# A change to a kernel

A Trainium2 kernel in raw Bass. Each change is traced through the code before it is run; then its result is given, and at the end why.

## The inputs

The reference program's inputs, by name, type and shape:

~~~text
x: float32 [2, 256, 64, 64]
L0_conv_gn_weight: float32 [256]
L0_conv_gn_bias: float32 [256]
L0_conv_qkv_weight: float32 [768, 256]
L0_conv_qkv_bias: float32 [768]
L0_conv_proj_weight: float32 [256, 256]
L0_conv_proj_bias: float32 [256]
L1_conv_gamma0: float32 [256]
L1_conv_beta0: float32 [256]
L1_conv_w0: float32 [256, 256, 3, 3]
L1_conv_gamma1: float32 [256]
L1_conv_beta1: float32 [256]
L1_conv_w1: float32 [256, 256, 3, 3]
~~~

## The kernel

This version passes the check below. Parts that the changes do not touch are left out, as marked.

~~~python
from contextlib import ExitStack
import numpy as np
import concourse.bass as bass
from concourse import mybir
ALU = mybir.AluOpType
ACT = mybir.ActivationFunctionType
F32 = mybir.dt.float32
F16 = mybir.dt.float16
AX = mybir.AxisListType
RMAX = bass.bass_isa.ReduceOp.max
P = 128
B, C, H, W = 2, 256, 64, 64
CB = C // P
HEADS = 4
HD = C // HEADS
GROUPS = 32
N = H * W
TB = 512
NB = N // TB
KT = N // P
QT = TB // P
UNITS = QT * NB
PBUF = 6
TAPS = 9
PW = W + 2
CR = 2 * TB // W
CT = CR * W
BLOCKS = H // CR
EPS = 1e-5
GN_EPS = BN_EPS = EPS
SHIFT = 32768.0
RANGE = 4096.0
GN_MAX = float(np.sqrt(C // GROUPS * N))
BN_MAX = float(np.sqrt(B * N))
GW, GB, QKVB, PB, BN0, BN1 = 0, 2, 4, 10, 12, 16
NPAR = 20
IDENT, GAVG, MASK = 0, P, 2 * P
NCONST = 2 * P + TB
# ... lines 39 to 54 stand in the diff
SUMS_AT = 2
def halves_until(it, kt):
    return it * len(DVE_HALVES) + sum(t <= kt for t in DVE_HALVES)
class Shared:
    pass
def build(nc, x, qkv_t, proj_t, w0_t, w1_t, par_d, const_d, out):
    x1_d = nc.dram_tensor("x1_scratch", (B, CB, P, N), F32, kind="Internal").ap()
    with ExitStack() as top:
        def sem(name):
            return top.enter_context(nc.semaphore(name))
        def sb(stack, name, shape, dt=F32):
            return stack.enter_context(nc.sbuf_tensor(name, shape, dt))
        ps = top.enter_context(nc.psum_tensor("ps", [P, 8, TB], F32))
        ps_s = ps[:, 0:4, :].rearrange("p (s h) n -> p s h n", s=2)
        ps_max = ps[:, 4:6, :]
        ps_o = ps[:, 6, :]
        ps_misc = ps[:, 7, :]
        par = sb(top, "par", [P, NPAR])
        const = sb(top, "const", [P, NCONST])
        signs0 = sb(top, "signs0", [P, CB, TAPS, C], F16)
        wf = sb(top, "wf", [P, TAPS * C])
        wsum = sb(top, "wsum", [P, 2, CB])
        y_tile = sb(top, "y_tile", [P, 2, CB, TB])
        proj_w = sb(top, "proj_w", [P, CB, C])
        ones = sb(top, "ones", [P, P])
        gn_a = sb(top, "gn_a", [P, B * CB])
        gn_b = sb(top, "gn_b", [P, B * CB])
# ... lines 82 to 84 left out
        qk_bias = sb(top, "qk_bias", [P, 4])
        proj_bias = sb(top, "proj_bias", [P, CB])
        bn_st = sb(top, "bn_st", [P, CB, B * NB, 6])
        xt = sb(top, "xt", [P, 2, CB, TB])
# ... lines 89 to 92 left out
        proj_ready = sem("proj_ready")
# ... lines 94 to 96 left out
        g.ps, g.ps_s, g.ps_max, g.ps_o, g.ps_misc, g.par, g.const = ps, ps_s, ps_max, ps_o, ps_misc, par, const
        g.signs0, g.wf, g.wsum, g.y_tile = signs0, wf, wsum, y_tile
        g.y_out, g.w_staged, g.wf_in, g.sign_done, g.wsum_ready = y_out, w_staged, wf_in, sign_done, wsum_ready
        g.proj_w, g.ones, g.gn_a, g.gn_b, g.bound, g.fscale = proj_w, ones, gn_a, gn_b, bound, fscale
        g.exp_scale, g.qk_bias, g.proj_bias, g.bn_st, g.xt = exp_scale, qk_bias, proj_bias, bn_st, xt
        g.x_used, g.x_in, g.pv_done, g.proj_ready = x_used, x_in, pv_done, proj_ready
        with ExitStack() as first:
            g.own = [slice(0, HD), slice(HD, P)]
            g.shift = sb(first, "shift", [P, P], F16)
            g.m_rows = sb(first, "m_rows", [P, 2, TB], F16)
            g.wst = sb(first, "wst", [P, CB, 3, P])
            g.y32 = sb(first, "y32", [P, 2, 2, TB])
            g.xn = sb(first, "xn", [P, 2, CB, TB])
            g.xn_in = [sem("xn_in0"), sem("xn_in1")]
# ... lines 111 to 113 left out
def sign_weights(nc, act, g, signs, layer, c):
    act.wait_ge(g.wf_in, 16 * (c + (layer * CB + 1)))
    nc.scalar.activation(signs[:, bass.ds(c, 1)].rearrange("p c t o -> p (c t o)"), g.wf[:],
                         ACT.Sign).then_inc(g.sign_done, 1)
    act.wait_ge(g.sign_done, c + (layer * CB + 1))
    nc.scalar.activation(g.wf[:], g.wf[:], ACT.Abs,
                         accum_out=g.wsum[:, layer, bass.ds(c, 1)]).then_inc(g.wsum_ready, 1)
def prologue(nc, x, qkv_t, proj_t, w0_t, par_d, const_d, g):
    par, const, ones = g.par, g.const, g.ones
    with ExitStack() as ctx:
        def sem(name):
            return ctx.enter_context(nc.semaphore(name))
        def sb(name, shape, dt=F32):
            return ctx.enter_context(nc.sbuf_tensor(name, shape, dt))
# ... lines 128 to 152 left out
        block = ctx.enter_context(nc.Block())
        @block.sync
        def _(sp):
            for i in range(B * CB):
                sp.dma_start(xf[:, i, :], x[i // CB, i % CB]).then_inc(xf_in[i], 16)
            for s in range(2):
                sp.dma_start(g.xn[:, s], x[0, :, :, s * TB:(s + 1) * TB].rearrange("c p n -> p c n")).then_inc(
                    g.xn_in[s], 16)
            sp.dma_start(g.wst[:].rearrange("p c j o -> p (c j o)"), qkv_t[0]).then_inc(g.w_staged, 16)
            sp.dma_start(g.wf[:], w0_t[0]).then_inc(g.wf_in, 16)
        @block.scalar
        def _(act):
# ... lines 165 to 174 left out
            nc.scalar.activation(spare[:], std[:], ACT.Exp, scale=-1.0)
        @block.gpsimd
        def _(pool):
# ... lines 178 to 182 left out
            for h in range(2):
                s0 = g.own[h].start
                nc.gpsimd.memset(g.shift[s0:s0 + QT, :], SHIFT).then_inc(pool_set, 1)
# ... lines 186 to 188 left out
        @block.tensor
        def _(pe):
            mm = nc.tensor.matmul
            pe.wait_ge(wq_abs_ready, 1)
            pe.wait_ge(xnb_ready, 1)
            for j in range(2):
                for hp in range(2):
                    for c in range(CB):
                        mm(g.ps_misc[:, 2 * j + hp:2 * j + hp + 1], wq_abs[:, hp, c, j, :], xnb[:, c:c + 1],
                           start=(c == 0), stop=(c == CB - 1))
            pe.wait_ge(proj_in, 16)
            for m in range(CB):
                for c in range(CB):
                    last = mm(g.ps_misc[:, 4 + m:5 + m], g.proj_w[:, c, m * P:(m + 1) * P],
# ... lines 203 to 206 left out
            mm(g.ps[:, 1, 0:2 * B * CB], const[:, GAVG:GAVG + P], mv[:].rearrange("p a b -> p (a b)"),
               start=True, stop=True).then_inc(gmean_mm, 1)
            pe.wait_ge(dev_ready, 1)
            mm(g.ps[:, 2, 0:B * CB], const[:, GAVG:GAVG + P], dev[:], start=True, stop=True).then_inc(gdev_mm, 1)
            pe.sem_inc(g.pv_done, 1)
            pe.sem_inc(g.proj_ready, 4)
        @block.vector
        def _(dve):
# ... lines 215 to 227 left out
            def stats(i):
                dve.wait_ge(xf_in[i], 16)
                for n in range(NB):
                    last = v.bn_stats(gn_st[:, i, n, :], xf[:, i, n * TB:(n + 1) * TB])
# ... lines 232 to 237 left out
            step(v.tensor_tensor(qkb[:], g.ps_misc[:, 0:4], apar[:, QKVB:QKVB + 4], ALU.add))
            step(v.tensor_tensor(g.proj_bias[:], g.ps_misc[:, 4:6], par[:, PB:PB + 2], ALU.add))
            step(v.tensor_reduce(loc[:, 0:2], qkb[:].rearrange("p (j h) -> p j h", j=2), AX.X, ALU.max))
            v.tensor_reduce(loc[:, 2:4], cbound[:], AX.X, ALU.max).then_inc(loc_ready, 1)
# ... lines 242 to 251 left out
            step(v.tensor_scalar(g.qk_bias[:, 0:2], par[:, QKVB:QKVB + 2], g.fscale[:, 0:1], None, ALU.mult))
            step(v.tensor_scalar(g.qk_bias[:, 2:4], par[:, QKVB + 2:QKVB + 4], g.fscale[:, 1:2], None, ALU.mult))
            dve.wait_ge(gdev_mm, 1)
            v.scalar_tensor_tensor(out=var[:], in0=g.ps[:, 2, 0:B * CB], scalar=GN_EPS, in1=mvg[:, :, 1],
                                   op0=ALU.add, op1=ALU.add).then_inc(var_ready, 1)
            dve.wait_ge(std_ready, 1)
            step(v.reciprocal(var[:], std[:]))
            for b in range(B):
                s = slice(b * CB, (b + 1) * CB)
                step(v.tensor_tensor(g.gn_a[:, s], var[:, s], par[:, GW:GW + 2], ALU.mult))
                step(v.tensor_tensor(tmp[:, s], mvg[:, s, 0], g.gn_a[:, s], ALU.mult))
                step(v.tensor_tensor(g.gn_b[:, s], par[:, GB:GB + 2], tmp[:, s], ALU.subtract))
            dve.sem_inc(g.x_used, 2)
def attention(nc, x, qkv_t, w0_t, x1_d, g):
    xt, y32, wst, x1t = g.xt, g.y32, g.wst, g.y_tile
    own, xn, shift, m_rows = g.own, g.xn, g.shift, g.m_rows
    ident = g.const[:, IDENT:IDENT + P]
    mask = g.const[0:QT, MASK:MASK + TB].rearrange("p (a n) -> p a n", a=QT)
    with ExitStack() as ctx:
        def sem(name):
            return ctx.enter_context(nc.semaphore(name))
        def sb(name, shape, dt=F32):
            return ctx.enter_context(nc.sbuf_tensor(name, shape, dt))
        k_hi, k_lo, q_hi, q_lo = (sb(n, [P, N], F16) for n in ("k_hi", "k_lo", "q_hi", "q_lo"))
        vals = sb("vals", [P, KT, P])
        prob = sb("prob", [P, PBUF, 2 * TB])
        acc_pool = sb("acc_pool", [P, 2, 2 * TB])
# ... lines 279 to 287 stand in the diff
        acc_dve = g.ps_misc
        xn_ready = sem("xn_ready")
        xn_begun = sem("xn_begun")
        y_ready = sem("y_ready")
        hi_ready = sem("hi_ready")
        qlo_done, klo_done = sem("qlo_done"), sem("klo_done")
        v_copied = sem("v_copied")
        s_ready = sem("s_ready")
        exp_done = sem("exp_done")
        dve_add, pool_add = sem("dve_add"), sem("pool_add")
        tot_ready = sem("tot_ready")
        sum_ready = sem("sum_ready")
        o_copied = sem("o_copied")
        half_copied = sem("half_copied")
        rec_ready = sem("rec_ready")
        norm_done = sem("norm_done")
        mx_ready, mx_used = sem("mx_ready"), sem("mx_used")
        m_max_done = sem("m_max_done")
        m_neg_ready = sem("m_neg_ready")
        m_rows_ready = sem("m_rows_ready")
# ... lines 308 to 314 stand in the diff
            return bass.ds(i * n, n)
        @block.sync
        def _(sp):
            def load(src, b, n, s, used):
                sp.wait_ge(g.x_used, used)
                sp.dma_start(xt[:, s], src[b, :, :, cols(n)].rearrange("c p n -> p c n")).then_inc(g.x_in[s], 16)
            def store(b, n, s):
                sp.wait_ge(x1_ready, (b * NB + n + 3) * CB)
                sp.dma_start(x1_d[b, :, :, cols(n)].rearrange("c p n -> p c n"), x1t[:, s]).then_inc(g.y_out[s], 16)
            for b in range(B):
                before = b * PER_BATCH
                for hp in range(2):
                    pair = b * 2 + hp
                    with sp.Fori(1, NB // 2) as n2:
                        for s in range(2):
                            load(x, b, n2 * 2 + s, s, n2 * 2 + (before + hp * (NB - 2) + s - 1))
                    if pair < B * 2 - 1:
                        sp.wait_ge(g.proj_ready, 4 + (pair + 1) * (3 * NB))
                        sp.dma_start(wst[:].rearrange("p c j o -> p (c j o)"),
                                     qkv_t[1 - hp]).then_inc(g.w_staged, 16)
                        for s in range(2):
                            sp.dma_start(xn[:, s], x[(pair + 1) // 2, :, :, s * TB:(s + 1) * TB].rearrange(
                                "c p n -> p c n")).then_inc(g.xn_in[s], 16)
                before += 2 * (NB - 2)
                for s in range(2):
                    load(x, b, s, s, 1 + s + before)
                with sp.Fori(1, NB // 2) as n2:
                    for s in range(2):
                        load(x, b, n2 * 2 + s, s, n2 * 2 + (before + 1 + s))
                        store(b, (n2 - 1) * 2 + s, s)
                if b < B - 1:
                    sp.wait_ge(g.wsum_ready, b + 1)
                    sp.dma_start(g.wf[:], w0_t[b + 1]).then_inc(g.wf_in, 16)
                for s in range(2):
                    store(b, NB - 2 + s, s)
        @block.gpsimd
        def _(pool):
            def split(b, hp, n2, s):
                pn = (b * 2 + hp) * NB + n2 * 2 + s
                pool.wait_ge(g.pv_done, 1 + (b * 2 + hp) * (NB * KT))
                pool.wait_ge(hi_ready, pn * 2 + 1)
                nc.gpsimd.tensor_tensor(q_lo[:, cols(n2 * 2 + s)], y32[:, s, 0], q_hi[:, cols(n2 * 2 + s)],
                                        ALU.subtract).then_inc(qlo_done, 1)
            def split_k(b, hp, n2, s):
                pn = (b * 2 + hp) * NB + n2 * 2 + s
                pool.wait_ge(hi_ready, pn * 2 + 2)
                nc.gpsimd.tensor_tensor(k_lo[:, cols(n2 * 2 + s)], y32[:, s, 1], k_hi[:, cols(n2 * 2 + s)],
                                        ALU.subtract).then_inc(klo_done, 1)
            def normalize_input(b, hp, n2, s):
                pn = (b * 2 + hp) * NB + n2 * 2 + s
                pool.wait_ge(g.x_in[s], b * (8 * PER_BATCH) + hp * (8 * (NB - 2)) + n2 * 16)
                pool.wait_ge(g.proj_ready, 1 + pn * 3)
                pool.wait_ge(qlo_done, 1 + pn)
# ... lines 368 to 374 stand in the diff
                pool.sem_inc(g.x_used, 1)
            def sums(it):
                acc = acc_pool[:, it % 2]
                for kt in range(KT):
                    n = it * KT + kt
                    pool.wait_ge(exp_done, n + 1)
                    tile = prob[:, n % PBUF]
                    if kt == 0:
                        if it >= 2:
                            pool.wait_ge(sum_ready, it - 1)
                        nc.gpsimd.tensor_copy(acc, tile).then_inc(pool_add, 1)
                        continue
                    pool.wait_ge(pool_add, n)
                    part = slice(TB, 2 * TB) if kt in DVE_HALVES else slice(0, 2 * TB)
                    nc.gpsimd.tensor_tensor(acc[:, part], acc[:, part], tile[:, part], ALU.add).then_inc(pool_add, 1)
                pool.wait_ge(pool_add, (it + 1) * KT)
                pool.wait_ge(half_copied, it + 1)
                nc.gpsimd.tensor_tensor(acc[:, 0:TB], acc[:, 0:TB], half_sum[:], ALU.add).then_inc(tot_ready, 1)
            pool.sem_inc(qlo_done, 2)
            pool.sem_inc(klo_done, 2)
            for b in range(B):
                for hp in range(2):
                    pair = b * 2 + hp
                    for n2 in range(NB // 2 - 1):
                        for s in range(2):
                            split(b, hp, n2, s)
                            pool.wait_ge(xn_ready, (pair * NB + 2) * CB)
                            normalize_input(b, hp, n2 + 1, s)
                            split_k(b, hp, n2, s)
                    for s in range(2):
                        split(b, hp, NB // 2 - 1, s)
                        split_k(b, hp, NB // 2 - 1, s)
                    for qb in range(NB):
                        sums(pair * NB + qb)
        @block.scalar
        def _(act):
            def project(b, hp, n2, s):
                pn = (b * 2 + hp) * NB + n2 * 2 + s
                for j in range(2):
# ... lines 414 to 424 stand in the diff
                    act.wait_ge(s_ready, n + 1)
                    if n >= PBUF:
                        old = n - PBUF
                        act.wait_ge(g.pv_done, 1 + (old + 1))
                        act.wait_ge(pool_add, old + 1)
                        if old % KT in DVE_HALVES:
                            act.wait_ge(dve_add, halves_until(old // KT, old % KT))
# ... lines 432 to 441 stand in the diff
                if it:
                    act.wait_ge(tot_ready, it)
                nc.scalar.activation(half_sum[:], acc_dve, ACT.Copy).then_inc(half_copied, 1)
            def copy_output(it):
# ... lines 446 to 472 stand in the diff
        def _(pe):
            mm = nc.tensor.matmul
            def project(b, hp, n2, s, maxima):
                it0 = (b * 2 + hp) * NB
                pn = it0 + n2 * 2 + s
                pe.wait_ge(g.w_staged, 16 * (b * 2 + hp + 1))
                pe.wait_ge(xn_ready, (pn + 1) * CB)
# ... lines 480 to 492 stand in the diff
                for t in range(QT):
# ... lines 494 to 526 stand in the diff
                pe.wait_ge(tot_ready, it + 1)
                for h in range(2):
                    last = mm(g.ps_misc[own[h], :], g.ones[:, 0:HD], acc_pool[:, it % 2, h * TB:(h + 1) * TB],
                              start=True, stop=True)
                last.then_inc(sum_ready, 1)
            def values(n):
                pe.wait_ge(exp_done, n + 1)
                kt = n % KT
                for h in range(2):
                    last = mm(g.ps_o[own[h], :], vals[:, kt, own[h]], prob[:, n % PBUF, h * TB:(h + 1) * TB],
                              start=(kt == 0), stop=(kt == KT - 1))
                last.then_inc(g.pv_done, 1)
            def scores(it, qb, kt, first):
                if kt >= 2 or not first:
                    pe.wait_ge(exp_done, it * KT + (kt - 1))
                keys = slice(kt * P, (kt + 1) * P)
                for k, q in ((k_hi, q_hi), (k_lo, q_hi), (k_hi, q_lo)):
                    for h in range(2):
                        mm(g.ps_s[:, kt % 2, h], k[own[h], keys], q[own[h], cols(qb)], start=(k is k_hi and q is q_hi),
                           stop=False)
                if kt == 0:
                    pe.wait_ge(m_rows_done, (it + 1) * 2)
                for h in range(2):
                    last = mm(g.ps_s[:, kt % 2, h], shift[own[h]], m_rows[own[h], qb % 2], start=False, stop=True)
# ... lines 551 to 564 stand in the diff
                    if group or not first:
                        for old in (kt - 2, kt - 1):
# ... lines 567 to 573 stand in the diff
            def output_projection(b, n2, s, later):
                pe.wait_ge(norm_done, b * (2 * NB * NP) + (2 * NB - later + 1) * NP)
                pe.wait_ge(x1_ready, (b * NB + n2 * 2 + s + 1) * CB)
                for m in range(CB):
                    for c in range(CB):
                        last = mm(g.ps_s[:, s, m], g.proj_w[:, c, m * P:(m + 1) * P],
                                  o_all[:, c, cols(n2 * 2 + s)], start=(c == 0), stop=(c == CB - 1))
                last.then_inc(out_ready, 1)
            for b in range(0, B):
# ... lines 583 to 605 stand in the diff
        def _(dve):
            v = nc.vector
            dve.sem_inc(v_copied, 2)
            dve.sem_inc(norm_done, NP)
            dve.sem_inc(mx_used, 1)
            dve.sem_inc(x1_ready, 2 * CB)
# ... lines 612 to 640 stand in the diff
            def write_max_rows(it, slot):
                dve.wait_ge(m_rows_ready, it + 1)
# ... lines 643 to 649 stand in the diff
                    dve.wait_ge(sum_ready, it + 1)
                c = slice(part * PS, (part + 1) * PS)
                v.reciprocal(g.ps_misc[:, c], g.ps_misc[:, c]).then_inc(rec_ready, 1)
            def normalize(it, part):
                if part == 0:
                    dve.wait_ge(o_copied, it + 2)
                hp, qb = it // NB % 2, it % NB
                c = slice(part * PS, (part + 1) * PS)
                dve.wait_ge(rec_ready, it * NP + (part + 1))
                v.tensor_tensor(o_all[:, hp, qb * TB + part * PS:qb * TB + (part + 1) * PS], o_raw[:, c],
                                g.ps_misc[:, c], ALU.mult).then_inc(norm_done, 1)
            def divide(it, part):
                if part:
                    normalize(it, part - 1)
                invert(it, part)
                if part == NP - 1:
                    normalize(it, part)
            def add_half(it, kt):
                if kt not in DVE_HALVES:
                    return
                done = halves_until(it, kt)
                dve.wait_ge(exp_done, it * KT + (kt + 1))
                tile = prob[:, (it * KT + kt) % PBUF, 0:TB]
                if kt == DVE_HALVES[0]:
                    if it % NB:
                        dve.wait_ge(norm_done, (it + 1) * NP)
                    v.tensor_copy(acc_dve, tile).then_inc(dve_add, 1)
                else:
                    dve.wait_ge(dve_add, done - 1)
# ... lines 679 to 703 stand in the diff
                dve.wait_ge(g.x_in[s], b * (8 * PER_BATCH) + 16 * (NB - 2) + (n2 + 1) * 16)
                dve.wait_ge(g.y_out[s], 16 * (b * (NB // 2) + n2 + 1))
                dve.wait_ge(x1_used, (nn + 1) * CB)
                for m in range(CB):
                    v.scalar_tensor_tensor(out=x1t[:, s, m], in0=g.ps_s[:, s, m],
                                           scalar=g.proj_bias[:, m:m + 1], in1=xt[:, s, m],
                                           op0=ALU.add, op1=ALU.add).then_inc(x1_ready, 1)
                dve.wait_ge(x1_ready, (nn + 3) * CB)
                dve.sem_inc(g.x_used, 1)
            def statistics(b, n2, s):
                nn = b * NB + n2 * 2 + s
                for m in range(CB):
                    v.bn_stats(g.bn_st[:, m, nn, :],
                               x1t[:, s, m]).then_inc(x1_used, 1)
# ... lines 718 to 736 stand in the diff
    with ExitStack() as ctx:
        def sem(name):
            return ctx.enter_context(nc.semaphore(name))
        def sb(name, shape, dt=F32):
            return ctx.enter_context(nc.sbuf_tensor(name, shape, dt))
        rows = sb("rows", [P, 2, CB, CR + 2, W])
        comb = sb("comb", [P, CB, 4, CR // 2, W])
        parts = sb("parts", [P, 2, CB, 2, 4, CR // 2, PW], F16)
        hid = sb("hid", [P, CB, B, N])
        signs1 = sb("signs1", [P, CB, TAPS, C], F16)
        wmid = sb("wmid", [P, 2, CB, 2, 3, C], F16)
        half1 = sb("half1", [P, CB, TB])
        mid = sb("mid", [P, CB, 2, TB])
        cs = sb("cs", [P, 2, 4])
        wmean = sb("wmean", [P, 1])
        bmv = sb("bmv", [P, CB, 2])
        bvar = sb("bvar", [P, CB])
        bstd = sb("bstd", [P, CB])
        brs = sb("brs", [P, CB])
        btmp = sb("btmp", [P, CB])
        bn_a = sb("bn_a", [P, 2, CB])
        bn_b = sb("bn_b", [P, 2, CB])
        signs = (g.signs0, signs1)
        res = [t[:].rearrange("p a c n -> p (a c n)").rearrange("p (m n) -> p m n", m=CB) for t in (g.xt, g.y_tile)]
# ... lines 761 to 777 left out
        block = ctx.enter_context(nc.Block())
        def where(k):
            b, q = k // BLOCKS % B, k % BLOCKS
            return b, q, max(q * CR - 1, 0), min((q + 1) * CR + 1, H)
        def slot_rows(k):
            b, q, first, end = where(k)
            return slice(first - (q * CR - 1), end - (q * CR - 1))
        @block.sync
        def _(sp):
            def load_rows(k):
                b, q, first, end = where(k)
                if k >= 2:
                    sp.wait_ge(comb_done, (k - 1) * CB * 4)
                for c in range(CB):
                    sp.dma_start(rows[:, k % 2, c, slot_rows(k), :].rearrange("p r w -> p (r w)"),
                                 x1_d[b, c, :, first * W:end * W]).then_inc(rows_in[k % 2][c], 16)
# ... lines 794 to 796 left out
            def load_residual(k):
                b, q, _, _ = where(k)
# ... lines 799 to 809 left out
            for k in range(B * BLOCKS):
                b, q, _, _ = where(k)
# ... lines 812 to 819 left out
        @block.gpsimd
        def _(pool):
# ... lines 822 to 835 left out
            for k in range(B * BLOCKS):
                b, q, _, _ = where(k)
# ... lines 838 to 842 left out
        @block.scalar
        def _(act):
            def relu(l, k, blocks=range(CB)):
                b, q, first, end = where(k)
                dst = rows[:, k % 2, :, slot_rows(k), :]
                for c in blocks:
# ... lines 849 to 852 left out
                    src = dst[:, c] if l == 0 else hid[:, c, b, first * W:end * W].rearrange("p (r w) -> p r w", w=W)
                    nc.scalar.activation(dst[:, c], src, ACT.Relu, bias=bn_b[:, l, c:c + 1],
                                         scale=bn_a[:, l, c:c + 1]).then_inc(relu_done, 1)
            def split_hi(k, blocks=range(CB)):
                if k >= 2:
                    act.wait_ge(conv_ready, (k - 1) * CB)
                for c in blocks:
                    for pos in range(4):
                        act.wait_ge(comb_done, (k * CB + c) * 4 + pos + 1)
                        nc.scalar.activation(parts[:, k % 2, c, 0, pos, :, 1:W + 1], comb[:, c, pos],
                                             ACT.Copy).then_inc(hi_done, 1)
            def half(l, k):
                for m in range(CB):
                    act.wait_ge(conv_ready, k * CB + m + 1)
                    act.wait_ge(mid_done, k * CB + m + 1)
                    nc.scalar.activation(half1[:, m], g.ps[:, 4 * m + 1, :], ACT.Copy,
                                         scale=cs[:, l, 1:2]).then_inc(half_done, 1)
# ... lines 870 to 888 left out
        @block.tensor
# ... lines 890 to 924 left out
        @block.vector
        def _(dve):
# ... lines 927 to 956 left out
            def combine(k):
                first = k % (B * BLOCKS) == 0
                b, q, _, _ = where(k)
# ... lines 960 to 966 left out
                for c in range(CB):
# ... lines 968 to 971 left out
                    for pos, (i, j, op) in enumerate(((0, 2, ALU.subtract), (1, 2, ALU.add), (2, 1, ALU.subtract),
                                                      (1, 3, ALU.subtract))):
                        v.tensor_tensor(comb[:, c, pos], r[i], r[j], op).then_inc(comb_done, 1)
                        if first and pos:
                            lo_part(k, c, pos - 1)
                    for pos in range(3 if first else 0, 4):
                        lo_part(k, c, pos)
            def evacuate(l, k):
                b, q, _, _ = where(k)
                for m in range(CB):
# ... lines 982 to 984 left out
                    for i in range(2):
                        last = v.scalar_tensor_tensor(out=mid[:, m, i], in0=g.ps[:, 4 * m + 2, :],
# ... lines 987 to 990 left out
                    for i in range(2):
                        last = v.scalar_tensor_tensor(out=dst[:, i], in0=prod[:, 3 * i],
                                                      scalar=cs[:, l, 3 * i:3 * i + 1],
                                                      in1=mid[:, m, i].rearrange("p (r w) -> p r w", w=W),
# ... lines 995 to 997 left out
                    if l == 0:
                        for j in range(2):
                            n = q * 2 + j
                            v.bn_stats(g.bn_st[:, m, b * NB + n, :],
                                       hid[:, m, b, n * TB:(n + 1) * TB]).then_inc(stats_done, 1)
# ... lines 1003 to 1015 left out
def constants():
# ... lines 1017 to 1020 left out
    for t in range(QT):
# ... lines 1022 to 1046 left out
~~~

## The check

Each version is built for the chip and then run in the instruction-level simulator with its race detector on. The run must end, and the outputs must be finite and agree with the reference within bounds. A version can fail by a data race, a semaphore race, a deadlock, NaN or inf, wrong values, a read of memory that it has not written, or a refusal by the build. The simulator fills memory that was never written with NaN and refuses most reads of bytes that still belong to an earlier tile. The race detector takes semaphore waits and drains, with what follows from them, as order. Queue order serves between TensorE's matmuls and transposes, except in the row-tile case below; on another engine it does not order a compute instruction's write after an earlier compute instruction's read, whatever the distance. It also counts as data races, when nothing orders them, two engines on one PSUM bank and 32-partition quadrant, reads included; two matmuls from different row tiles of one tiling mode into one bank and quadrant; and two Pool instructions in which different Q7 cores both read or both write the same 16 partitions, the cores being counted from each operand's start partition. A wait on an engine's compute instruction covers its earlier compute instructions. Most reads of SBUF or PSUM bytes last written under another tensor's name are refused, padding included.

## Change 1, to the kernel above

~~~diff
--- before.py
+++ after.py
@@ -39,16 +39,30 @@
 BLOCKS_A = 2 * B * NB
 PER_BATCH = 2 * (NB - 2) + NB
 GROUPS_A = KT // 2
-MID_AT = (6, 11)
+LEAD = 2
 ROWS_AT = GROUPS_A - 1
-def units_of(group):
-    if group >= ROWS_AT:
-        return [], [], []
-    first = 2 * group + sum(m < group for m in MID_AT)
-    if group in MID_AT:
-        return [first], [first + 1], [first + 2]
-    return [], [first], [first + 1]
-DVE_HALVES = [kt for kt in range(11, KT - 2) if kt not in (15, 20, 25)]
+NEGATE_AT = GROUPS_A - 1 - LEAD
+def units_of(qb, group):
+    at = [(qb + 1) * UNITS + 2 * (group + LEAD) + i for i in range(2)]
+    return [(a // UNITS, a % UNITS) for a in at if a < NB * UNITS]
+def units_beside(kb):
+    own = [(0, t * NB + kb - 1) for t in range(QT)]
+    return own, [(1, kb - (NB - 2 * LEAD))] if kb >= NB - 2 * LEAD else []
+def unit_places():
+    order = []
+    for kb in range(1, NB):
+        own, early = units_beside(kb)
+        order += early + own
+    order += units_beside(NB)[0]
+    for qb in range(NB):
+        for group in range(GROUPS_A):
+            order += units_of(qb, group)
+    return {unit: i for i, unit in enumerate(order)}
+PLACE = unit_places()
+PAIR_UNITS = NB * UNITS
+assert len(PLACE) == PAIR_UNITS
+DVE_HALVES = list(range(11, 27))
+HALF_AT = 29
 DIVIDE_AT = {(4, 0): 0, (4, 1): 1, (5, 0): 2, (5, 1): 3}
 NP = len(DIVIDE_AT)
 PS = TB // NP
@@ -279,9 +293,7 @@
         half_sum = sb("half_sum", [P, TB])
         o_raw = sb("o_raw", [P, TB])
         o_all = sb("o_all", [P, CB, N])
-        pair_bias = sb("pair_bias", [P, 2])
-        pair_gn = sb("pair_gn", [P, 2, CB])
-        m_part = sb("m_part", [P, 2, UNITS])
+        m_part = sb("m_part", [P, 2, 2, UNITS])
         m_max = sb("m_max", [P, 2 * QT])
         m_neg = sb("m_neg", [P, 2 * QT])
         ps_v = [g.ps_o, g.ps_misc]
@@ -308,7 +320,6 @@
         m_rows_done = sem("m_rows_done")
         out_ready = sem("out_ready")
         x1_ready = sem("x1_ready")
-        bias_ready = sem("bias_ready")
         x1_used = sem("x1_used")
         block = ctx.enter_context(nc.Block())
         def cols(i, n=TB):
@@ -368,7 +379,8 @@
                 pool.wait_ge(klo_done, pn)
                 pool.sem_inc(xn_begun, 1)
                 for c in range(CB):
-                    nc.gpsimd.tensor_scalar(xn[:, s, c], xt[:, s, c], pair_gn[:, 0, c:c + 1], pair_gn[:, 1, c:c + 1],
+                    nc.gpsimd.tensor_scalar(xn[:, s, c], xt[:, s, c], g.gn_a[:, b * CB + c:b * CB + c + 1],
+                                            g.gn_b[:, b * CB + c:b * CB + c + 1],
                                             ALU.mult, ALU.add).then_inc(xn_ready, 1)
                 pool.wait_ge(xn_ready, (pn + 1) * CB)
                 pool.wait_ge(g.x_used, b * PER_BATCH + hp * (NB - 2) + n2 * 2 + s)
@@ -414,11 +426,14 @@
                     act.wait_ge(g.proj_ready, 4 + pn * 3 + j + 1)
                     act.wait_ge(klo_done if j else qlo_done, 1 + pn)
                     nc.scalar.activation(y32[:, s, j], g.ps_s[:, s, j], ACT.Identity,
-                                         bias=pair_bias[:, j:j + 1],
+                                         bias=g.qk_bias[:, hp + 2 * j:hp + 2 * j + 1],
                                          scale=g.fscale[:, j:j + 1]).then_inc(y_ready, 1)
                     act.wait_ge(y_ready, 4 + pn * 2 + (j + 1))
                     nc.scalar.activation((k_hi if j else q_hi)[:, cols(n2 * 2 + s)], y32[:, s, j],
                                          ACT.Copy).then_inc(hi_ready, 1)
+                act.wait_ge(g.proj_ready, 4 + (pn + 1) * 3)
+                nc.scalar.activation(vals[:, (n2 * 2 + s) * QT:(n2 * 2 + s + 1) * QT, :],
+                                     ps_v[s].rearrange("p (t d) -> p t d", t=QT), ACT.Copy).then_inc(v_copied, 1)
             def softmax(it, first, last):
                 for kt in range(KT):
                     n = it * KT + kt
@@ -432,10 +447,10 @@
                     nc.scalar.activation(prob[:, n % PBUF], g.ps_s[:, kt % 2].rearrange("p h n -> p (h n)"),
                                          ACT.Exp, scale=g.exp_scale[:]).then_inc(exp_done, 1)
                     if kt == 1 and not first:
-                        copy_half(it - 1)
                         copy_output(it - 1)
+                    if kt == HALF_AT:
+                        copy_half(it)
                 if last:
-                    copy_half(it)
                     copy_output(it)
             def copy_half(it):
                 act.wait_ge(dve_add, halves_until(it, KT - 1))
@@ -446,27 +461,26 @@
                 act.wait_ge(g.pv_done, 1 + (it + 1) * KT)
                 act.wait_ge(norm_done, (it + 1) * NP)
                 nc.scalar.activation(o_raw[:], g.ps_o, ACT.Copy).then_inc(o_copied, 1)
+            def normalize_first(b, hp):
+                for s in range(2):
+                    act.wait_ge(g.xn_in[s], 16 * (b * 2 + hp + 1))
+                    for c in range(CB):
+                        i = b * CB + c
+                        nc.scalar.activation(xn[:, s, c], xn[:, s, c], ACT.Identity, bias=g.gn_b[:, i:i + 1],
+                                             scale=g.gn_a[:, i:i + 1]).then_inc(xn_ready, 1)
             act.sem_inc(o_copied, 1)
             act.sem_inc(y_ready, 4)
+            normalize_first(0, 0)
             for b in range(B):
                 for hp in range(2):
                     it0 = (b * 2 + hp) * NB
-                    for j, gn in enumerate((g.gn_a, g.gn_b)):
-                        nc.scalar.activation(pair_gn[:, j], gn[:, bass.ds(b * CB, CB)], ACT.Copy)
-                    for j in range(2):
-                        last = nc.scalar.activation(pair_bias[:, j:j + 1], g.qk_bias[:, bass.ds(hp + 2 * j, 1)], ACT.Copy)
-                    last.then_inc(bias_ready, 1)
-                    act.wait_ge(bias_ready, b * 2 + hp + 1)
-                    for s in range(2):
-                        act.wait_ge(g.xn_in[s], 16 * (b * 2 + hp + 1))
-                        for c in range(CB):
-                            nc.scalar.activation(xn[:, s, c], xn[:, s, c], ACT.Identity, bias=pair_gn[:, 1, c:c + 1],
-                                                 scale=pair_gn[:, 0, c:c + 1]).then_inc(xn_ready, 1)
                     act.wait_ge(g.pv_done, 1 + it0 * KT)
                     for n2 in range(NB // 2):
                         for s in range(2):
                             project(b, hp, n2, s)
                     for qb in range(NB):
+                        if qb == NB - 2 and it0 + NB < 2 * B * NB:
+                            normalize_first((b * 2 + hp + 1) // 2, 1 - hp)
                         softmax(it0 + qb, qb == 0, qb == NB - 1)
                 sign_weights(nc, act, g, g.signs0, 0, b)
         @block.tensor
@@ -480,13 +494,21 @@
                 pe.wait_ge(y_ready, 2 + pn * 2)
                 if not maxima:
                     pe.wait_ge(x1_ready, (b * NB + 1 + s) * CB)
+                kb = n2 * 2 + s
+                these, early = units_beside(kb) if maxima else ([], [])
+                if maxima:
+                    pe.wait_ge(hi_ready, 2 * (it0 + kb - 1))
                 for j in range(2):
                     for c in range(CB):
                         ins = mm(g.ps_s[:, s, j], wst[:, c, j, :], xn[:, s, c, :], start=(c == 0), stop=(c == CB - 1))
                         if c == CB - 1:
                             ins.then_inc(g.proj_ready, 1)
+                        if j == 0 and c == 0:
+                            maxima_of(it0, early)
                         if maxima and c:
-                            first_maxima(it0, n2 - 1, s, [j])
+                            if j == 0:
+                                pe.wait_ge(hi_ready, 2 * (it0 + kb))
+                            maxima_of(it0, these[j:j + 1])
                 pe.wait_ge(v_copied, 1 + pn)
                 if not maxima:
                     pe.wait_ge(norm_done if s else o_copied, it0 * NP + NP if s else it0 + 1)
@@ -494,33 +516,34 @@
                     for c in range(CB):
                         last = mm(ps_v[s][:, t * P:(t + 1) * P], xn[:, s, c, t * P:(t + 1) * P], wst[:, c, 2, :],
                                   start=(c == 0), stop=(c == CB - 1))
-                    if maxima and t == 1:
-                        first_maxima(it0, n2 - 1, s, [2])
+                    if t == 1:
+                        maxima_of(it0, these[2:3])
                 last.then_inc(g.proj_ready, 1)
-                if maxima:
-                    first_maxima(it0, n2 - 1, s, [3])
-            def first_maxima(it, n2, s, units):
-                kb = n2 * 2 + s
-                if units[0] == 0:
-                    pe.wait_ge(hi_ready, 2 * (it + kb + 1))
-                for t in units:
-                    pe.wait_ge(mx_used, 1 + it * UNITS + kb * QT + t)
-                    for h in range(2):
-                        last = mm(g.ps_max[:, h], q_hi[own[h], t * P:(t + 1) * P],
-                                  k_hi[own[h], kb * TB:(kb + 1) * TB], start=True, stop=True)
-                    last.then_inc(mx_ready, 1)
-            def next_maxima(it, qb, units):
-                for u in units:
-                    t, kb = u // NB, u % NB
-                    pe.wait_ge(mx_used, 1 + it * UNITS + u)
-                    for h in range(2):
-                        last = mm(g.ps_max[:, h], q_hi[own[h], qb * TB + t * P:qb * TB + (t + 1) * P],
-                                  k_hi[own[h], kb * TB:(kb + 1) * TB], start=True, stop=True)
-                    last.then_inc(mx_ready, 1)
+                maxima_of(it0, these[3:4])
+            def maximum(it0, unit, into):
+                block, u = unit
+                t, kb = u // NB, u % NB
+                for h in range(2):
+                    last = mm(into[:, h], q_hi[own[h], block * TB + t * P:block * TB + (t + 1) * P],
+                              k_hi[own[h], kb * TB:(kb + 1) * TB], start=True, stop=True)
+                last.then_inc(mx_ready, 1)
+            def maxima_of(it0, units):
+                for unit in units:
+                    pe.wait_ge(mx_used, 1 + it0 * UNITS + PLACE[unit])
+                    maximum(it0, unit, g.ps_max)
+            def last_first_maxima(it0):
+                units = units_beside(NB)[0]
+                pe.wait_ge(hi_ready, 2 * (it0 + NB))
+                pe.wait_ge(mx_used, 1 + it0 * UNITS + PLACE[units[0]])
+                maximum(it0, units[0], g.ps_max)
+                maximum(it0, units[1], g.ps_s[:, 0])
+                maximum(it0, units[2], g.ps_s[:, 1])
+                pe.wait_ge(mx_used, 1 + it0 * UNITS + PLACE[units[1]])
+                maximum(it0, units[3], g.ps_max)
             def max_rows(it):
                 pe.wait_ge(m_neg_ready, it + 1)
                 for h in range(2):
-                    last = mm(g.ps_max[0:QT, 1, h * P:(h + 1) * P], m_neg[:, h * QT:(h + 1) * QT], ident,
+                    last = mm(g.ps_misc[0:QT, h * P:(h + 1) * P], m_neg[:, h * QT:(h + 1) * QT], ident,
                               start=True, stop=True)
                 last.then_inc(m_rows_ready, 1)
             def column_sums(it):
@@ -551,14 +574,15 @@
                 last.then_inc(s_ready, 1)
             def query_block(it, qb):
                 first, last = qb == 0, qb == NB - 1
+                it0 = it - qb
                 for group in range(GROUPS_A):
                     kt = 2 * group
-                    mid, early, late = ([], [], []) if last else units_of(group)
+                    units = units_of(qb, group)
                     scores(it, qb, kt, first)
-                    next_maxima(it + 1, qb + 1, mid)
                     scores(it, qb, kt + 1, first)
-                    next_maxima(it + 1, qb + 1, early)
+                    maxima_of(it0, units[0:1])
                     if group == ROWS_AT and not last:
+                        pe.wait_ge(half_copied, it + 1)
                         max_rows(it + 1)
                     if group == 1 and not first:
                         pe.wait_ge(o_copied, it + 1)
@@ -567,7 +591,7 @@
                             values(it * KT + old)
                     if group == SUMS_AT and not first:
                         column_sums(it - 1)
-                    next_maxima(it + 1, qb + 1, late)
+                    maxima_of(it0, units[1:2])
                 if last:
                     for old in (KT - 2, KT - 1):
                         values(it * KT + old)
@@ -583,23 +607,25 @@
                 for hp in range(0, 2):
                     pair = b * 2 + hp
                     it0 = pair * NB
-                    for s in range(2):
-                        project(b, hp, 0, s, False)
+                    project(b, hp, 0, 0, False)
+                    if hp:
+                        column_sums(it0 - 1)
+                    project(b, hp, 0, 1, False)
                     for n2 in range(1, NB // 2):
                         for s in range(2):
                             project(b, hp, n2, s, True)
-                    for s in range(2):
-                        first_maxima(it0, NB // 2 - 1, s, range(QT))
+                    last_first_maxima(it0)
                     pe.wait_ge(klo_done, 2 + it0 + NB)
                     pe.wait_ge(qlo_done, 2 + it0 + NB)
                     pe.wait_ge(v_copied, 2 + it0 + NB)
                     max_rows(it0)
                     for qb in range(NB):
                         query_block(it0 + qb, qb)
-                    column_sums(it0 + (NB - 1))
                 for n2 in range(0, NB // 2 - 1):
                     for s in range(2):
                         output_projection(b, n2, s, 1)
+                    if n2 == 0:
+                        column_sums(b * 2 * NB + 2 * NB - 1)
                 output_projection(b, NB // 2 - 1, 0, 1)
                 output_projection(b, NB // 2 - 1, 1, 0)
         @block.vector
@@ -612,29 +638,21 @@
             dve.sem_inc(x1_used, 2 * CB)
             for s in range(2):
                 dve.sem_inc(g.y_out[s], 16)
-            def copy_v(b, hp, n2, s):
-                pn = (b * 2 + hp) * NB + n2 * 2 + s
-                dve.wait_ge(g.proj_ready, 4 + (pn + 1) * 3)
-                v.tensor_copy(vals[:, bass.ds((n2 * 2 + s) * QT, QT), :],
-                              ps_v[s].rearrange("p (t d) -> p t d", t=QT)).then_inc(v_copied, 1)
-            def first_maxima(it, n2, s, units):
-                for t in units:
-                    dve.wait_ge(mx_ready, it * UNITS + (n2 * 2 + s) * QT + (t + 1))
-                    v.tensor_reduce(m_part[:, :, t * NB + (n2 * 2 + s)], g.ps_max, AX.X, ALU.max).then_inc(mx_used, 1)
-            def project_step(b, hp, n2, s):
-                it0 = (b * 2 + hp) * NB
-                before = (n2 - 1 + s, 1 - s)
-                first_maxima(it0, n2 - 1, s, [0])
-                copy_v(b, hp, *before)
-                first_maxima(it0, n2 - 1, s, [1])
-                first_maxima(it0, n2 - 1, s, [2, 3])
-            def next_maxima(it, units):
-                for u in units:
-                    dve.wait_ge(mx_ready, it * UNITS + (u + 1))
-                    v.tensor_reduce(m_part[:, :, u], g.ps_max, AX.X, ALU.max).then_inc(mx_used, 1)
+            def maxima_of(it0, units, where=()):
+                for i, unit in enumerate(units):
+                    block, u = unit
+                    dve.wait_ge(mx_ready, it0 * UNITS + PLACE[unit] + 1)
+                    v.tensor_reduce(m_part[:, block % 2, :, u], where[i] if where else g.ps_max, AX.X,
+                                    ALU.max).then_inc(mx_used, 1)
+            def project_step(it0, kb):
+                these, early = units_beside(kb)
+                maxima_of(it0, early)
+                maxima_of(it0, these)
             def negate_max(it):
-                dve.wait_ge(mx_used, 1 + it * UNITS + UNITS)
-                v.tensor_reduce(m_max[:], m_part[:].rearrange("p h (t k) -> p (h t) k", k=NB), AX.X,
+                block = it % NB
+                done = max(PLACE[block, u] for u in range(UNITS)) + 1
+                dve.wait_ge(mx_used, 1 + (it - block) * UNITS + done)
+                v.tensor_reduce(m_max[:], m_part[:, block % 2].rearrange("p h (t k) -> p (h t) k", k=NB), AX.X,
                                 ALU.max).then_inc(m_max_done, 1)
                 dve.wait_ge(m_max_done, it + 1)
                 v.tensor_scalar(m_neg[:], m_max[:], -1.0 / SHIFT, None, ALU.mult).then_inc(m_neg_ready, 1)
@@ -643,7 +661,7 @@
                 for h in range(2):
                     s0 = own[h].start
                     v.tensor_tensor(m_rows[s0:s0 + QT, slot].rearrange("p (a n) -> p a n", a=QT),
-                                    g.ps_max[0:QT, 1, h * P:(h + 1) * P].unsqueeze(1).to_broadcast([QT, QT, P]),
+                                    g.ps_misc[0:QT, h * P:(h + 1) * P].unsqueeze(1).to_broadcast([QT, QT, P]),
                                     mask, ALU.mult).then_inc(m_rows_done, 1)
             def invert(it, part):
                 if part == 0:
@@ -679,25 +697,22 @@
                     v.tensor_tensor(acc_dve, acc_dve, tile, ALU.add).then_inc(dve_add, 1)
             def query_block(it, qb):
                 first, last = qb == 0, qb == NB - 1
+                it0 = it - qb
                 for group in range(GROUPS_A):
-                    mid, early, late = ([], [], []) if last else units_of(group)
-                    next_maxima(it + 1, mid)
-                    next_maxima(it + 1, early)
+                    units = units_of(qb, group)
+                    maxima_of(it0, units[0:1])
                     if group == ROWS_AT and not last:
                         write_max_rows(it + 1, (qb + 1) % 2)
                     if group:
                         add_half(it, 2 * group - 1)
                     if (group, 0) in DIVIDE_AT and not first:
                         divide(it - 1, DIVIDE_AT[group, 0])
-                    next_maxima(it + 1, late)
-                    if group == ROWS_AT - 1 and not last:
+                    maxima_of(it0, units[1:2])
+                    if group == NEGATE_AT and not last:
                         negate_max(it + 1)
                     add_half(it, 2 * group)
                     if (group, 1) in DIVIDE_AT and not first:
                         divide(it - 1, DIVIDE_AT[group, 1])
-                if last:
-                    for part in range(NP):
-                        divide(it, part)
             def residual(b, n2, s):
                 nn = b * NB + n2 * 2 + s
                 dve.wait_ge(out_ready, nn + 1)
@@ -718,19 +733,22 @@
             for b in range(B):
                 for hp in range(2):
                     it0 = (b * 2 + hp) * NB
-                    copy_v(b, hp, 0, 0)
-                    for n2 in range(1, NB // 2):
-                        for s in range(2):
-                            project_step(b, hp, n2, s)
-                    copy_v(b, hp, NB // 2 - 1, 1)
-                    for s in range(2):
-                        first_maxima(it0, NB // 2 - 1, s, range(QT))
+                    if hp:
+                        for part in range(NP):
+                            divide(it0 - 1, part)
+                    for kb in range(1, NB):
+                        project_step(it0, kb)
+                    maxima_of(it0, units_beside(NB)[0], (g.ps_max, g.ps_s[:, 0], g.ps_s[:, 1], g.ps_max))
                     negate_max(it0)
                     write_max_rows(it0, 0)
                     for qb in range(NB):
                         query_block(it0 + qb, qb)
                 for n2 in range(NB // 2):
+                    if n2 == 1:
+                        for part in range(NP):
+                            divide((b + 1) * 2 * NB - 1, part)
                     for s in range(2):
+                        residual(b, n2, s)
                         residual(b, n2, s)
                         statistics(b, n2, s)
 def convolutions(nc, x1_d, w1_t, out, g):
~~~

### Trace

1. Hunks in order.
- Constants: `MID_AT` goes; `LEAD = 2`, `NEGATE_AT = 13`, `PLACE`, `HALF_AT = 29`; `DVE_HALVES` becomes 11..26, 16 entries.
- SBUF: `pair_bias` and `pair_gn` go; `m_part` is [P, 2, 2, 32]; semaphore `bias_ready` goes.
- Pool `normalize_input` reads `g.gn_a`/`g.gn_b` directly.
- ACT `project` uses `g.qk_bias` and takes over the `vals` copy with `v_copied`; `copy_half` moves to kt 29; `normalize_first` moves to qb 6 of the previous pair.
- PE: maxima are reordered through `PLACE`; the last first-maxima use `ps_s`; `max_rows` writes `ps_misc` (bank 7); `column_sums` of a pair's last block moves.
- DVE: `maxima_of`, `negate_max` on an `m_part` slot, `write_max_rows` from `ps_misc`, and the last `divide` moves later.
- DVE tail loop: a new `if n2 == 1` divide, and a second `residual(b, n2, s)` before `statistics`.

2. Counts of `PLACE`. Here UNITS = 32 and NB = 8. `units_beside` gives 4 own units for kb 1..8 (32) and early units (1,0)..(1,3) at kb 4..7. `units_of(0, 0)` gives 36, 37, that is (1,4), (1,5), and the sequence runs to 255, which is 220 units. The sum is 256, so the assert holds. At group 13 of qb 0 the pair is 62, 63, which ends block 1, and `negate_max` follows `units[1:2]` there. Groups 14 and 15 write block 2 into slot 0 while block 1 is in slot 1. The earlier read of slot 0 was followed by `dve.wait_ge(m_max_done, it + 1)`, which orders the reuse.

3. Can the maxima deadlock or overrun `ps_max`? PE waits `mx_used >= 1 + it0*32 + PLACE`; the semaphore starts at 1, so all earlier units must have been reduced. In `last_first_maxima` the places are 32..35 relative to early units; unit 0 goes to `ps_max`, units 1 and 2 to `ps_s`, and unit 3 waits `1 + PLACE[units[1]]`, so unit 0 has been reduced. `ps_s` is free because `hi_ready` 2*(it0+8) follows ACT's `y_ready` reads. The next `scores` come after `m_neg_ready`, which follows all reductions. Order is complete.

4. Bank 7. Does `max_rows` at group 15 destroy the half sum? PE first waits `half_copied, it + 1`, raised by ACT's read of `acc_dve`. ACT issues it after exp 29 and needs `dve_add` of 16 per block; DVE's last add is kt 26 at group 13. `scores(31)` needs only exp 29. Nothing cycles. `write_max_rows` reads bank 7, and the next writers (`column_sums` at group 2, `add_half` at kt 11) come after PE's `m_rows_done` wait at kt 0 and what `exp_done` carries from it.

5. `half_sum` is overwritten at kt 29 after `tot_ready, it`, so Pool's earlier read is finished. That one is covered.

6. ACT's `vals` copy: the previous pair's reads of `vals` end at `act.wait_ge(g.pv_done, 1 + it0 * KT)`, and the new wait `4 + (pn + 1) * 3` is the V projection's own increment. ACT may read PSUM and write SBUF. PE refills `ps_v[s]` after `v_copied, 1 + pn`, with 2 preset. For the first two blocks it also waits `o_copied` and `norm_done`; at hp 1 the DVE divides `it0 - 1` before its maxima and PE issues `column_sums` between s = 0 and s = 1. The chain advances.

7. `normalize_first` at qb 6: SP reloads `xn` after `proj_ready` 4 + (pair+1)*24, which is all PE reads of `xn`. ACT waits `xn_in` before it rewrites. The pair's Pool increments of `xn_ready` were waited by PE before that `proj_ready`. The bound `it0 + NB < 32` skips the last pair. The direct bias operands were written in the prologue, before its block ends. No unordered access appears.

8. Tail loop, b = 0, n2 = 0, s = 0, nn = 0. `x1_ready` is preset to 2*CB = 4. The first `residual` writes `x1t[:, 0, 0]` and `x1t[:, 0, 1]`, raises it to 6, waits `(nn + 3) * CB` = 6, and increments `g.x_used`. Does the second call merely repeat harmless work? It recomputes the same values: `in0` is `g.ps_s`, `in1` is `xt`, and the output is a separate buffer. All its entry waits (`out_ready` 1, `x_in`, `y_out`, `x1_used` CB) are already met. It raises `x1_ready` to 8, but its closing wait is again for 6, met already by the first call.

9. `statistics(0, 0, 0)` then runs `v.bn_stats(..., x1t[:, s, m])` with no wait for the second call's writes. The Trainium skill's VectorE page states that the DRAIN does not make a same-engine read-after-write safe and that AWS's compiler treats one as needing a semaphore. Write m = 1 of the second call directly precedes the first `bn_stats`, and no wait separates the m = 0 write from the `bn_stats` that reads it. This is an unordered read after write on `x1t`.

10. Other users of `x1_ready`. PE's `output_projection` for nn = 2 waits `(nn + 1) * CB` = 6 and then writes `g.ps_s[:, 0, m]`; its `norm_done` wait was met in earlier blocks (`later` is 1). The first call's increments satisfy it, while the second call still reads those banks. PE and DVE are then unordered on one PSUM bank. The `column_sums` between them waits only for `tot_ready`, not for the second call. SP's `store(0, 0, 0)` waits `x1_ready` 6 too, so its DMA may read `x1t[:, 0]` against the second write.

11. `g.x_used` also runs ahead. After 14 (2 preset plus 12 from Pool), block 0 should bring 15 and block 1 bring 16. Now block 0 alone brings 16, so `load(b, 3, 1, 16)` may overwrite `xt[:, 1]` before block 1's residual has read it. That could give wrong values as well, yet it is itself a missing order on the same bytes.

12. Is a hang possible instead? The duplicated call only adds counts, and every wait is `>=`, so no wait becomes unreachable. A semaphore race on `x_used` in batch 1, between DVE and Pool increments, is conceivable but comes later.

13. Weighing: the reordered maxima, bank 7 and the moved copies are ordered by the lines quoted. The duplicated `residual` leaves its writes and PSUM reads outside the waits ahead of `bn_stats`, the store and PE's next write of those banks, on every schedule, from the first block of the tail in batch 0. The forecast is a data race, first on `x1t` (second residual against `bn_stats` or the store) or on the `ps_s` banks against PE.

Verdict before the run: it fails with a data race (chance of passing: 3 in 100).

### Result

The version deadlocked.

~~~text
DeadlockException: Deadlock detected!
simulate(): machine quiescent with 52 timeline(s) still parked — deadlock:
  core 0 I-25562: parked on SemWait { wait: SyncWait { sync_type: semaphore, id: 151, ant_name: Some("mx_ready"), wait_mode: sem_ge_imm, wait_value: Some(1), wait_reg: None }, receive_overhead_ns: 7 }
  core 0 I-32105: parked on SemWait { wait: SyncWait { sync_type: semaphore, id: 100, ant_name: Some("x_used"), wait_mode: sem_ge_reg, wait_value: None, wait_reg: Some("SP_tmp_231") }, receive_overhead_ns: 0 }
  core 0 I-4117: parked on SemWait { wait: SyncWait { sync_type: semaphore, id: 106, ant_name: Some("proj_ready"), wait_mode: sem_ge_imm, wait_value: Some(12), wait_reg: None }, receive_overhead_ns: 4 }
[cut]
~~~

## Trying a fix

DVE is parked on `mx_ready` 1, the first maximum (place 0); the ACT number is `proj_ready` 12 = 4 + 2*3 + 2, block 2's second projection. The rest is cut. `PLACE` and DVE's `project_step` start at kb 1, but PE calls `project(b, hp, 0, 1, False)`, and `units_beside(kb) if maxima else ([], [])` drops its four units. In block 2, PE raises `proj_ready` to 4 + 6 + 1 = 11, then `maxima_of` at place 4 waits `mx_used` 5, which stays 1. PE must issue units from kb 1 yet keep the `not maxima` waits, so the gates must test `kb`; passing True would lose those waits. Steps 8 to 11 found a second fault, the duplicated `residual`, hidden by this stop; the added call must go too.

~~~diff
--- before.py
+++ after.py
@@ -496,6 +496,6 @@
                     pe.wait_ge(x1_ready, (b * NB + 1 + s) * CB)
                 kb = n2 * 2 + s
-                these, early = units_beside(kb) if maxima else ([], [])
-                if maxima:
+                these, early = units_beside(kb) if kb else ([], [])
+                if kb:
                     pe.wait_ge(hi_ready, 2 * (it0 + kb - 1))
                 for j in range(2):
@@ -506,5 +506,5 @@
                         if j == 0 and c == 0:
                             maxima_of(it0, early)
-                        if maxima and c:
+                        if kb and c:
                             if j == 0:
                                 pe.wait_ge(hi_ready, 2 * (it0 + kb))
@@ -749,5 +749,4 @@
                             divide((b + 1) * 2 * NB - 1, part)
                     for s in range(2):
-                        residual(b, n2, s)
                         residual(b, n2, s)
                         statistics(b, n2, s)
~~~

PE now issues 28 units at kb 1 to 7, 4 early and 4 last ones, in the order of `PLACE`. At kb 1 it waits for block 0's `hi_ready`, which needs nothing later from PE. At hp 1 the second unit waits for DVE's divides, whose `column_sums` PE has already issued. One `residual` restores the counts of `x1_ready` and `x_used`. The risk left is a race in the moved bank 7 or `vals` work that the early stop hid; the waits traced there hold. Chance of passing: 87 in 100.

The patched version passed the check.

The pass confirms that with the `kb` gates and a single `residual` the check ends with no race reported; no chip ran it. The patch cures both faults: PE now issues the four units of kb = 1, and the tail has its old counts back. It gives up nothing the change set out to do. One run tested both edits together, so neither is proven alone, and no other printed place needs mending.

## Why change 1 failed

The rule comes from the code: each counted wait needs its increment, so PE must issue the units that DVE waits for, in the same order. Before the change both engines lagged one trip, `n2 - 1`, and took the last two blocks over `range(QT)`. The new lag of one block made kb = 1 a maxima block, while its flag stayed False.

A chip would hang too; the Trainium skill's page on debugging hangs lists unsatisfiable semaphore waits as a cause.

The trace in hindsight. Step 3 went wrong. It quoted PE's wait `1 + it0*32 + PLACE` and took "all earlier units must have been reduced" as attainable. It checked `last_first_maxima`, not the first trip, and did not set PE's issued units beside DVE's `for kb in range(1, NB)`. Step 2's assert counts the table, not what PE issues. Step 6's "The chain advances" holds for the first two blocks, whose waits it lists, but not beyond them: PE stops in block 2, before that block's V projection. Step 12 dismissed a hang after looking only at the duplicated `residual`, and step 13 called the maxima ordered.

The second fault, in steps 8 to 11, is read correctly from the code. The hang comes first, so no run showed it. The patched version calls `residual` once and does not have it. Step 13's ranking put this later fault ahead of one in the first pair.

To carry over. When a change moves work shared by two engines onto a common order table, list for the first trips which units each engine issues or waits for, and compare the two lists. An assert on the table's length does not show that the producer issues every entry.
